# First raw-Bass version of the conditional channel mix plus gated low-rank FFN, pipelined over two row tiles per step with split float32r matmuls

A Trainium2 kernel in raw Bass, reviewed for correctness before it was run.

## The reference

~~~python
import numpy as np
import jax
import jax.numpy as jnp
def _softmax(x, axis=-1):
    return jax.nn.softmax(x, axis=axis)
def _gelu(x):
    return jax.nn.gelu(x, approximate=True)
def _silu(x):
    return jax.nn.silu(x)
def _sigmoid(x):
    return jax.nn.sigmoid(x)
def _layernorm(x, axis=-1, eps=1e-05):
    m = jnp.mean(x, axis=axis, keepdims=True)
    v = jnp.var(x, axis=axis, keepdims=True)
    return (x - m) / jnp.sqrt(v + eps)
def _scatter_add(tgt, idx, src, axis=0):
    return tgt.at[idx].add(src)
def _segment_sum(src, seg, n):
    return jax.ops.segment_sum(src, seg, n)
kernel_name = 'mk_adaln_ffn_d1_seqx_r8_55236c'
def setup_inputs(seed: int=0):
    np.random.seed(seed)
    _w = jnp.asarray
    def _rec_inputs():
        import jax
        import jax.numpy as jnp
        _rk = jax.random.key(seed)
        x = -7.109e-05 + 0.9999 * jax.random.normal(jax.random.fold_in(_rk, 1), (128, 32, 512), jnp.float32)
        _lenS = 32 - jax.random.randint(jax.random.fold_in(_rk, 7), (128,), 0, max(1, 32 // 4) + 1, jnp.int32)
        _lenS2 = 32 - jax.random.randint(jax.random.fold_in(_rk, 8), (128,), 0, max(1, 32 // 4) + 1, jnp.int32)
        itok_B_0_15 = jax.random.randint(jax.random.fold_in(_rk, 11), (128,), 0, 16, jnp.int32)
        return (x, itok_B_0_15)
    x, itok_B_0_15 = _rec_inputs()
    def _L0_cond_setup():
        import jax, jax.numpy as jnp
        import numpy as np
        B, C, T = (64, 32, 512)
        S, D = (16, 32)
        key = jax.random.key(seed)
        k1, k2, k3 = jax.random.split(key, 3)
        x = jax.random.normal(k1, (B, C, T), dtype=jnp.float32)
        condition = jax.random.randint(k2, (B,), 0, S, dtype=jnp.int64)
        bound = float(np.sqrt(6.0 / C))
        weights = jax.random.uniform(k3, (S, C, D), dtype=jnp.float32, minval=-bound, maxval=bound)
        return {'x': x, 'condition': condition, 'weights': weights}
    _L0_cond_all = _L0_cond_setup()
    _L0_cond_in = {k: v for k, v in _L0_cond_all.items() if k in ('weights',)}
    del _L0_cond_all
    def _L0_ffn_setup():
        import jax, jax.numpy as jnp
        import numpy as np
        C_CLAMP = 0.5
        EPS = 1e-06
        key = jax.random.key(seed)
        ks = jax.random.split(key, 6)
        B_, S, D, O, R, E = (4, 256, 512, 512, 16, 8)
        x = jax.random.normal(ks[0], (B_, S, D), dtype=jnp.float32)
        W = jax.random.normal(ks[1], (O, D), dtype=jnp.float32) * (1.0 / np.sqrt(D))
        b = jax.random.normal(ks[2], (O,), dtype=jnp.float32) * 0.01
        A = jax.random.normal(ks[3], (E, D, R), dtype=jnp.float32) * (1.0 / np.sqrt(D))
        Bm = jax.random.normal(ks[4], (E, R, O), dtype=jnp.float32) * (1.0 / np.sqrt(R))
        p_scores = jax.random.uniform(ks[5], (E,), dtype=jnp.float32)
        return {'x': x, 'W': W, 'b': b, 'A': A, 'B': Bm, 'p_scores': p_scores}
    _L0_ffn_all = _L0_ffn_setup()
    _L0_ffn_in = {k: v for k, v in _L0_ffn_all.items() if k in ('W', 'b', 'A', 'B', 'p_scores')}
    del _L0_ffn_all
    return {'x': x, 'itok_B_0_15': itok_B_0_15, 'L0_cond_weights': _L0_cond_in['weights'], 'L0_ffn_W': _L0_ffn_in['W'], 'L0_ffn_b': _L0_ffn_in['b'], 'L0_ffn_A': _L0_ffn_in['A'], 'L0_ffn_B': _L0_ffn_in['B'], 'L0_ffn_p_scores': _L0_ffn_in['p_scores']}
def reference(x, itok_B_0_15, L0_cond_weights, L0_ffn_W, L0_ffn_b, L0_ffn_A, L0_ffn_B, L0_ffn_p_scores):
    import jax
    import jax.numpy as jnp
    def _L0_cond_ref(x, condition, weights):
        import jax, jax.numpy as jnp
        import numpy as np
        B, C, T = (64, 32, 512)
        S, D = (16, 32)
        W = weights[condition]
        return jnp.einsum('bct,bcd->bdt', x, W)
    def _L0_ffn_ref(x, W, b, A, B, p_scores):
        import jax, jax.numpy as jnp
        import numpy as np
        C_CLAMP = 0.5
        EPS = 1e-06
        z = jnp.einsum('bsd,od->bso', x, W) + b
        u = jnp.einsum('bsd,edr->ebsr', x, A)
        m = jnp.einsum('ebsr,ero,e->bso', u, B, p_scores)
        norm_z = jnp.linalg.norm(z, axis=-1, keepdims=True)
        norm_m = jnp.linalg.norm(m, axis=-1, keepdims=True)
        gamma = jnp.minimum(C_CLAMP * norm_z / (norm_m + EPS), 1.0)
        return z + gamma * m
    x = x + _L0_ffn_ref(_L0_cond_ref(x, itok_B_0_15, L0_cond_weights), L0_ffn_W, L0_ffn_b, L0_ffn_A, L0_ffn_B, L0_ffn_p_scores)
    return x
_drawn_inputs = setup_inputs
def setup_inputs(seed=0):
    import zlib
    import numpy as np
    out = dict(_drawn_inputs(seed))
    spreads = {}
    factors = {'L0_ffn_b': 8.0}
    for name, (base, spread) in spreads.items():
        noise = np.random.default_rng([zlib.crc32(name.encode()), seed]).standard_normal(out[name].shape)
        drawn = base * np.exp(spread * noise) if base else spread * noise
        out[name] = jnp.asarray(drawn.astype(out[name].dtype))
    for name, factor in factors.items():
        out[name] = (out[name] * factor).astype(out[name].dtype)
    return out
~~~

## The kernel

A first version; none has passed the check yet.

The kernel fuses the per-batch channel mix, the dense product with bias, the eight-expert low-rank product, the norm-ratio gate and the residual into one pass over 4096 rows, 256 rows per step. Each matmul operand is split into a rounded float32r part and a float32r remainder, and three products of the parts stand in for one fp32 product. The mix weights for eight batches are gathered by index into a block-diagonal tile. The mix for step s+1 runs between the FFN products of step s, and five engines are kept in step by explicit semaphores.

~~~python
from contextlib import ExitStack
import concourse.bass as bass
from concourse import mybir
F32 = mybir.dt.float32
F32R = mybir.dt.float32r
I32 = mybir.dt.int32
ALU = mybir.AluOpType
ACT = mybir.ActivationFunctionType
P = 128
TILES = 2
CLAMP = 0.5
EPS = 1e-6
def adaln_ffn(nc, x, cond, cond_w, w_t, bias, a_t, b_lora, p_scores, out):
    batches, chan, feat = x.shape
    nbatch = P // chan
    rows = batches * chan
    steps = rows // (P * TILES)
    K = feat // P
    O = w_t.shape[1]
    R = a_t.shape[1]
    experts = p_scores.shape[0]
    assert O == feat and R == P and nbatch * chan == P and steps % 2 == 0 and steps >= 4
    x_rows = x.rearrange("b c t -> (b c) t")
    out_rows = out.rearrange("b c t -> (b c) t")
    mix_rows = cond_w.rearrange("s c d -> (s c) d")
    with ExitStack() as ctx:
        def sb(name, shape, dt=F32):
            return ctx.enter_context(nc.sbuf_tensor(name, shape, dt))
        def psum(name, shape):
            return ctx.enter_context(nc.psum_tensor(name, shape, F32))
        def sem(name):
            return ctx.enter_context(nc.semaphore(name))
        def slots(make, name, n, *a):
            return [make(f"{name}{i}", *a) for i in range(n)]
        w_raw = sb("w_raw", [P, K, O])
        w_hi = sb("w_hi", [P, K, O], F32R)
        w_lo = sb("w_lo", [P, K, O], F32R)
        a_raw = sb("a_raw", [P, K, R])
        a_hi = sb("a_hi", [P, K, R], F32R)
        a_lo = sb("a_lo", [P, K, R], F32R)
        b_raw = sb("b_raw", [P, O])
        b_scaled = sb("b_scaled", [P, O])
        b_hi = sb("b_hi", [P, O], F32R)
        b_lo = sb("b_lo", [P, O], F32R)
        p_col = sb("p_col", [P, 1])
        bias_all = sb("bias_all", [P, O])
        cond_row = sb("cond_row", [1, batches], I32)
        mix_raw = slots(sb, "mix_raw", 2, [P, TILES * P])
        mix_hi = sb("mix_hi", [P, TILES * P], F32R)
        mix_lo = sb("mix_lo", [P, TILES * P], F32R)
        x_raw = [slots(sb, f"x_raw{par}_", TILES, [P, feat]) for par in range(2)]
        x_hi = slots(sb, "x_hi", TILES, [P, feat], F32R)
        x_lo = slots(sb, "x_lo", TILES, [P, feat], F32R)
        ht_hi = sb("ht_hi", [P, K, TILES * P], F32R)
        ht_lo = sb("ht_lo", [P, K, TILES * P], F32R)
        ut_hi = sb("ut_hi", [P, TILES * P], F32R)
        ut_lo = sb("ut_lo", [P, TILES * P], F32R)
        z_sb = slots(sb, "z_sb", TILES, [P, O])
        resid = slots(sb, "resid", TILES, [P, O])
        out_sb = slots(sb, "out_sb", TILES, [P, O])
        z_squares = slots(sb, "z_squares", TILES, [P, O])
        m_squares = slots(sb, "m_squares", TILES, [P, O])
        sumsq = slots(sb, "sumsq", TILES, [P, 2])
        norms = slots(sb, "norms", TILES, [P, 2])
        gam = slots(sb, "gam", TILES, [P, 3])
        h_ps = slots(psum, "h_ps", TILES, [P, K, P])
        z_ps = slots(psum, "z_ps", TILES, [P, O])
        m_ps = slots(psum, "m_ps", TILES, [P, O])
        u_ps = psum("u_ps", [P, TILES * P])
        cond_in = sem("cond_in")
        w_in = slots(sem, "w_in", K)
        a_in = sem("a_in")
        b_in = sem("b_in")
        p_in = sem("p_in")
        bias_in = sem("bias_in")
        mix_in = slots(sem, "mix_in", 2)
        x_in = [slots(sem, f"x_in{par}_", TILES) for par in range(2)]
        stored = slots(sem, "stored", TILES)
        mix_zeroed = sem("mix_zeroed")
        w_hi_done = sem("w_hi_done")
        w_lo_done = sem("w_lo_done")
        a_hi_done = sem("a_hi_done")
        a_lo_done = sem("a_lo_done")
        b_scaled_done = sem("b_scaled_done")
        b_hi_done = sem("b_hi_done")
        b_lo_done = sem("b_lo_done")
        x_hi_done = slots(sem, "x_hi_done", TILES)
        x_lo_done = slots(sem, "x_lo_done", TILES)
        mix_hi_done = sem("mix_hi_done")
        mix_lo_done = sem("mix_lo_done")
        h_done = slots(sem, "h_done", TILES)
        ht_hi_done = slots(sem, "ht_hi_done", TILES)
        ht_lo_done = slots(sem, "ht_lo_done", TILES)
        z_done = slots(sem, "z_done", TILES)
        z_biased = slots(sem, "z_biased", TILES)
        z_squared = slots(sem, "z_squared", TILES)
        resid_done = slots(sem, "resid_done", TILES)
        u_done = sem("u_done")
        ut_hi_done = sem("ut_hi_done")
        ut_lo_done = sem("ut_lo_done")
        m_done = slots(sem, "m_done", TILES)
        m_squared = slots(sem, "m_squared", TILES)
        norms_done = slots(sem, "norms_done", TILES)
        gam_part = slots(sem, "gam_part", TILES)
        gam_clamped = slots(sem, "gam_clamped", TILES)
        out_done = slots(sem, "out_done", TILES)
        block = ctx.enter_context(nc.Block())
        def pairs(eng, step):
            with eng.Fori(0, steps // 2 - 1) as pair:
                for par in range(2):
                    step(2 * pair + par, pair, par, True, True)
            last = steps // 2 - 1
            for par in range(2):
                step(2 * last + par, last, par, par == 0, False)
        @block.sync
        def _(sp):
            def load_x(s, par, j):
                sp.dma_start(x_raw[par][j][:, :], x_rows[bass.ds((s * TILES + j) * P, P), :])\
                    .then_inc(x_in[par][j], 16)
            def load_mix(s, par):
                for n in range(TILES * nbatch):
                    lo = n % nbatch * chan
                    which = sp.value_load(cond_row[0:1, bass.ds(s * TILES * nbatch + n, 1)],
                                          min_val=0, max_val=cond_w.shape[0] - 1)
                    sp.dma_start(mix_raw[par][lo:lo + chan, n * chan:(n + 1) * chan],
                                 mix_rows[bass.ds(which * chan, chan), :]).then_inc(mix_in[par], 16)
            sp.dma_start(cond_row[:, :], cond.rearrange("(a b) -> a b", a=1)).then_inc(cond_in, 16)
            for j in range(TILES):
                load_x(0, 0, j)
            sp.wait_ge(cond_in, 16)
            sp.wait_ge(mix_zeroed, 2)
            load_mix(0, 0)
            for j in range(TILES):
                load_x(1, 1, j)
            load_mix(1, 1)
            def step(s, pair, par, has_next, has_after_next):
                if has_after_next:
                    sp.wait_ge(mix_hi_done, s + 1)
                    sp.wait_ge(mix_lo_done, s + 1)
                    load_mix(s + 2, par)
                    for j in range(TILES):
                        sp.wait_ge(resid_done[j], s + 1)
                        load_x(s + 2, par, j)
                for j in range(TILES):
                    sp.wait_ge(out_done[j], s + 1)
                    sp.dma_start(out_rows[bass.ds((s * TILES + j) * P, P), :], out_sb[j][:, :])\
                        .then_inc(stored[j], 16)
            pairs(sp, step)
            for j in range(TILES):
                sp.wait_ge(stored[j], 16 * steps)
        @block.gpsimd
        def _(pool):
            for par in range(2):
                nc.gpsimd.memset(mix_raw[par][:, :], 0.0).then_inc(mix_zeroed, 1)
            def step(s, pair, par, has_next, has_after_next):
                for j in range(TILES):
                    pool.wait_ge(z_biased[j], s + 1)
                    pool.wait_ge(out_done[j], s)
                    pool.wait_ge(x_in[par][j], 16 * pair + 16)
                    nc.gpsimd.tensor_tensor(resid[j][:, :], z_sb[j][:, :], x_raw[par][j][:, :], ALU.add)\
                        .then_inc(resid_done[j], 1)
            pairs(pool, step)
        @block.scalar
        def _(act):
            act.dma_start(w_raw[:, 0, :], w_t[0:P, :]).then_inc(w_in[0], 16)
            act.dma_start(w_raw[:, 1, :], w_t[P:2 * P, :]).then_inc(w_in[1], 16)
            act.dma_start(a_raw[:, :, :], a_t.rearrange("(k p) r -> p k r", p=P)).then_inc(a_in, 16)
            for k in range(2, K):
                act.dma_start(w_raw[:, k, :], w_t[k * P:(k + 1) * P, :]).then_inc(w_in[k], 16)
            act.dma_start(b_raw[:, :], b_lora).then_inc(b_in, 16)
            with nc.allow_non_contiguous_dma(reason="one score for each partition, once"):
                act.dma_start(p_col[:, :], p_scores.rearrange("(e a) -> e a", a=1)
                              .unsqueeze(1).to_broadcast([experts, P // experts, 1])).then_inc(p_in, 16)
            act.dma_start(bias_all[:, :], bias.rearrange("(a o) -> a o", a=1).to_broadcast([P, O]))\
                .then_inc(bias_in, 16)
            def split_mix(par, pair):
                act.wait_ge(mix_in[par], 16 * TILES * nbatch * (pair + 1))
                nc.scalar.copy(mix_hi[:, :], mix_raw[par][:, :]).then_inc(mix_hi_done, 1)
            def split_x(j, par, pair):
                act.wait_ge(x_in[par][j], 16 * pair + 16)
                nc.scalar.copy(x_hi[j][:, :], x_raw[par][j][:, :]).then_inc(x_hi_done[j], 1)
            def split_ht(j, s):
                act.wait_ge(h_done[j], s + 1)
                nc.scalar.copy(ht_hi[:, :, j * P:(j + 1) * P], h_ps[j][:, :, :]).then_inc(ht_hi_done[j], 1)
            split_x(0, 0, 0)
            split_mix(0, 0)
            split_x(1, 0, 0)
            for k in range(K):
                act.wait_ge(w_in[k], 16)
                nc.scalar.copy(w_hi[:, k, :], w_raw[:, k, :]).then_inc(w_hi_done, 1)
                if k == 0:
                    split_ht(0, 0)
                if k == 1:
                    split_ht(1, 0)
                if k == 2:
                    act.wait_ge(a_in, 16)
                    nc.scalar.copy(a_hi[:, :, :], a_raw[:, :, :]).then_inc(a_hi_done, 1)
            act.wait_ge(b_scaled_done, 1)
            nc.scalar.copy(b_hi[:, :], b_scaled[:, :]).then_inc(b_hi_done, 1)
            def step(s, pair, par, has_next, has_after_next):
                nxt = 1 - par
                nxt_pair = pair + par
                if has_next:
                    for j in range(TILES):
                        act.wait_ge(h_done[j], s + 1)
                    split_x(0, nxt, nxt_pair)
                    split_mix(nxt, nxt_pair)
                    split_x(1, nxt, nxt_pair)
                def square_z(j):
                    act.wait_ge(z_biased[j], s + 1)
                    act.wait_ge(out_done[j], s)
                    nc.scalar.activation(z_squares[j][:, :], z_sb[j][:, :], ACT.Square,
                                         accum_out=sumsq[j][:, 0:1]).then_inc(z_squared[j], 1)
                def square_m(j):
                    act.wait_ge(m_done[j], s + 1)
                    nc.scalar.activation(m_squares[j][:, :], m_ps[j][:, :], ACT.Square,
                                         accum_out=sumsq[j][:, 1:2]).then_inc(m_squared[j], 1)
                def norms_of(j):
                    act.wait_ge(z_squared[j], s + 1)
                    act.wait_ge(m_squared[j], s + 1)
                    nc.scalar.activation(norms[j][:, :], sumsq[j][:, :], ACT.Sqrt).then_inc(norms_done[j], 1)
                square_z(0)
                act.wait_ge(u_done, s + 1)
                nc.scalar.copy(ut_hi[:, :], u_ps[:, :]).then_inc(ut_hi_done, 1)
                if has_next:
                    split_ht(0, s + 1)
                square_z(1)
                square_m(0)
                norms_of(0)
                if has_next:
                    split_ht(1, s + 1)
                square_m(1)
                norms_of(1)
            pairs(act, step)
        @block.vector
        def _(dve):
            def split_mix(s, par):
                dve.wait_ge(mix_hi_done, s + 1)
                nc.vector.tensor_tensor(mix_lo[:, :], mix_raw[par][:, :], mix_hi[:, :].bitcast(F32),
                                        ALU.subtract).then_inc(mix_lo_done, 1)
            def split_x(j, s, par):
                dve.wait_ge(x_hi_done[j], s + 1)
                nc.vector.tensor_tensor(x_lo[j][:, :], x_raw[par][j][:, :], x_hi[j][:, :].bitcast(F32),
                                        ALU.subtract).then_inc(x_lo_done[j], 1)
            def split_ht(j, s):
                dve.wait_ge(ht_hi_done[j], s + 1)
                at = slice(j * P, (j + 1) * P)
                nc.vector.tensor_tensor(ht_lo[:, :, at], h_ps[j][:, :, :], ht_hi[:, :, at].bitcast(F32),
                                        ALU.subtract).then_inc(ht_lo_done[j], 1)
            split_x(0, 0, 0)
            split_mix(0, 0)
            split_x(1, 0, 0)
            for k in range(K):
                dve.wait_ge(w_hi_done, k + 1)
                nc.vector.tensor_tensor(w_lo[:, k, :], w_raw[:, k, :], w_hi[:, k, :].bitcast(F32),
                                        ALU.subtract).then_inc(w_lo_done, 1)
                if k == 0:
                    split_ht(0, 0)
                if k == 1:
                    split_ht(1, 0)
                if k == 2:
                    dve.wait_ge(a_hi_done, 1)
                    nc.vector.tensor_tensor(a_lo[:, :, :], a_raw[:, :, :], a_hi[:, :, :].bitcast(F32),
                                            ALU.subtract).then_inc(a_lo_done, 1)
            dve.wait_ge(b_in, 16)
            dve.wait_ge(p_in, 16)
            nc.vector.tensor_scalar(b_scaled[:, :], b_raw[:, :], p_col[:, 0:1], None, ALU.mult)\
                .then_inc(b_scaled_done, 1)
            dve.wait_ge(b_hi_done, 1)
            nc.vector.tensor_tensor(b_lo[:, :], b_scaled[:, :], b_hi[:, :].bitcast(F32), ALU.subtract)\
                .then_inc(b_lo_done, 1)
            dve.wait_ge(bias_in, 16)
            def step(s, pair, par, has_next, has_after_next):
                nxt = 1 - par
                def add_bias(j):
                    dve.wait_ge(z_done[j], s + 1)
                    dve.wait_ge(z_squared[j], s)
                    dve.wait_ge(resid_done[j], s)
                    nc.vector.tensor_tensor(z_sb[j][:, :], z_ps[j][:, :], bias_all[:, :], ALU.add)\
                        .then_inc(z_biased[j], 1)
                def output(j):
                    dve.wait_ge(norms_done[j], s + 1)
                    nc.vector.tensor_scalar(gam[j][:, 0:1], norms[j][:, 1:2], EPS, None, ALU.add)\
                        .then_inc(gam_part[j], 1)
                    dve.wait_ge(gam_part[j], 3 * s + 1)
                    nc.vector.reciprocal(gam[j][:, 1:2], gam[j][:, 0:1]).then_inc(gam_part[j], 1)
                    dve.wait_ge(gam_part[j], 3 * s + 2)
                    nc.vector.scalar_tensor_tensor(out=gam[j][:, 2:3], in0=norms[j][:, 0:1], scalar=CLAMP,
                                                   in1=gam[j][:, 1:2], op0=ALU.mult, op1=ALU.mult)\
                        .then_inc(gam_part[j], 1)
                    dve.wait_ge(gam_part[j], 3 * s + 3)
                    nc.vector.tensor_scalar(gam[j][:, 0:1], gam[j][:, 2:3], 1.0, None, ALU.min)\
                        .then_inc(gam_clamped[j], 1)
                    dve.wait_ge(gam_clamped[j], s + 1)
                    dve.wait_ge(resid_done[j], s + 1)
                    dve.wait_ge(stored[j], 16 * s)
                    nc.vector.scalar_tensor_tensor(out=out_sb[j][:, :], in0=m_ps[j][:, :],
                                                   scalar=gam[j][:, 0:1], in1=resid[j][:, :],
                                                   op0=ALU.mult, op1=ALU.add).then_inc(out_done[j], 1)
                if has_next:
                    split_x(0, s + 1, nxt)
                    split_mix(s + 1, nxt)
                add_bias(0)
                dve.wait_ge(ut_hi_done, s + 1)
                nc.vector.tensor_tensor(ut_lo[:, :], u_ps[:, :], ut_hi[:, :].bitcast(F32), ALU.subtract)\
                    .then_inc(ut_lo_done, 1)
                if has_next:
                    split_ht(0, s + 1)
                    split_x(1, s + 1, nxt)
                add_bias(1)
                output(0)
                if has_next:
                    split_ht(1, s + 1)
                output(1)
            pairs(dve, step)
        @block.tensor
        def _(pe):
            def mix_channels(j, s):
                pe.wait_ge(x_hi_done[j], s + 1)
                pe.wait_ge(x_lo_done[j], s + 1)
                pe.wait_ge(mix_hi_done, s + 1)
                pe.wait_ge(mix_lo_done, s + 1)
                cols = slice(j * P, (j + 1) * P)
                for k in range(K):
                    at = slice(k * P, (k + 1) * P)
                    nc.tensor.matmul(h_ps[j][:, k, :], x_hi[j][:, at], mix_hi[:, cols], start=True, stop=False)
                    nc.tensor.matmul(h_ps[j][:, k, :], x_hi[j][:, at], mix_lo[:, cols], start=False, stop=False)
                    last = nc.tensor.matmul(h_ps[j][:, k, :], x_lo[j][:, at], mix_hi[:, cols],
                                            start=False, stop=True)
                last.then_inc(h_done[j], 1)
            for j in range(TILES):
                mix_channels(j, 0)
            def step(s, pair, par, has_next, has_after_next):
                def product_z(j):
                    pe.wait_ge(ht_hi_done[j], s + 1)
                    pe.wait_ge(ht_lo_done[j], s + 1)
                    pe.wait_ge(z_biased[j], s)
                    rows_j = slice(j * P, (j + 1) * P)
                    for k in range(K):
                        pe.wait_ge(w_lo_done, k + 1)
                        nc.tensor.matmul(z_ps[j][:, :], ht_hi[:, k, rows_j], w_hi[:, k, :],
                                         start=(k == 0), stop=False)
                        nc.tensor.matmul(z_ps[j][:, :], ht_hi[:, k, rows_j], w_lo[:, k, :],
                                         start=False, stop=False)
                        last = nc.tensor.matmul(z_ps[j][:, :], ht_lo[:, k, rows_j], w_hi[:, k, :],
                                                start=False, stop=(k == K - 1))
                    last.then_inc(z_done[j], 1)
                def product_u():
                    pe.wait_ge(ht_hi_done[1], s + 1)
                    pe.wait_ge(ht_lo_done[1], s + 1)
                    pe.wait_ge(a_lo_done, 1)
                    for k in range(K):
                        nc.tensor.matmul(u_ps[:, :], a_hi[:, k, :], ht_hi[:, k, :], start=(k == 0), stop=False)
                        nc.tensor.matmul(u_ps[:, :], a_hi[:, k, :], ht_lo[:, k, :], start=False, stop=False)
                        last = nc.tensor.matmul(u_ps[:, :], a_lo[:, k, :], ht_hi[:, k, :],
                                                start=False, stop=(k == K - 1))
                    last.then_inc(u_done, 1)
                def product_m(j):
                    pe.wait_ge(ut_hi_done, s + 1)
                    pe.wait_ge(ut_lo_done, s + 1)
                    pe.wait_ge(b_lo_done, 1)
                    pe.wait_ge(out_done[j], s)
                    rows_j = slice(j * P, (j + 1) * P)
                    nc.tensor.matmul(m_ps[j][:, :], ut_hi[:, rows_j], b_hi[:, :], start=True, stop=False)
                    nc.tensor.matmul(m_ps[j][:, :], ut_hi[:, rows_j], b_lo[:, :], start=False, stop=False)
                    nc.tensor.matmul(m_ps[j][:, :], ut_lo[:, rows_j], b_hi[:, :], start=False, stop=True)\
                        .then_inc(m_done[j], 1)
                product_z(0)
                product_u()
                if has_next:
                    mix_channels(0, s + 1)
                product_z(1)
                product_m(0)
                if has_next:
                    mix_channels(1, s + 1)
                product_m(1)
            pairs(pe, step)
def kernel(x, itok_B_0_15, L0_cond_weights, L0_ffn_W, L0_ffn_b, L0_ffn_A, L0_ffn_B, L0_ffn_p_scores):
    import numpy as np
    import concourse.bacc as bacc
    from concourse.bass_utils import run_bass_kernel_spmd
    nc = bacc.Bacc("TRN2", target_bir_lowering=False, num_devices=1)
    feat = L0_ffn_W.shape[1]
    a = np.asarray(L0_ffn_A)
    b = np.asarray(L0_ffn_B)
    arrays = {
        "x": np.ascontiguousarray(x),
        "cond": np.ascontiguousarray(itok_B_0_15),
        "cond_w": np.ascontiguousarray(L0_cond_weights),
        "w_t": np.ascontiguousarray(np.asarray(L0_ffn_W).T),
        "bias": np.ascontiguousarray(L0_ffn_b),
        "a_t": np.ascontiguousarray(a.transpose(1, 0, 2).reshape(feat, -1)),
        "b_lora": np.ascontiguousarray(b.reshape(-1, b.shape[-1])),
        "p_scores": np.ascontiguousarray(L0_ffn_p_scores),
    }
    args = [nc.dram_tensor(f"in_{n}", v.shape, mybir.dt.from_np(v.dtype), kind="ExternalInput").ap()
            for n, v in arrays.items()]
    out = nc.dram_tensor("out_0", arrays["x"].shape, F32, kind="ExternalOutput").ap()
    adaln_ffn(nc, *args, out)
    r = run_bass_kernel_spmd(nc, [{f"in_{n}": v for n, v in arrays.items()}], core_ids=[0])
    return r.results[0]["out_0"]
~~~

## The check

The check is the build for the chip, then a run in the instruction-level simulator with its race detector on. The run must end, and the outputs must be finite and agree with the reference within bounds. The ways it can end:

A. it passes
B. a data race: two accesses to the same memory (SBUF, PSUM or DRAM) that nothing orders, a PSUM bank conflict among them
C. a semaphore race: a wait that different increments can meet, or an increment or clear that is not ordered with a wait and can change what the wait sees
D. deadlock or hang: instructions wait on each other for ever, whether the build finds the cycle, the simulator stops, or the run times out
E. NaN or inf turns up in an output or on the way
F. wrong values: finite, but they differ from the reference by more than the check allows
G. a read of memory that was never written or still holds another tile's data, or an access out of bounds
H. the build refuses the kernel: no space, an operand or instruction that the hardware rules do not allow, or a check of the builder such as low-precision accumulation
I. the chip stops the program with an error

## The review, before the run

Sizes: chan 32, nbatch 4, steps 16, K 4, R 128. The `Fori` runs pairs 0 to 6, and the last pair is unrolled. Loads cover steps 0 and 1 in the prologue and `s + 2` = 2 to 15 in the loop. The last row offset is 31·128 and the last `cond_row` index is 127, both in bounds.

**Space.** SBUF use is roughly 90 KiB per partition. PSUM holds six one-bank tensors and the half-bank `u_ps`, seven banks with none shared.

**`x_raw`.** The reload waits `resid_done[j] >= s + 1`. That follows `z_biased`, `z_done`, `ht_hi_done` and `h_done`, and PE passed `x_hi_done` and `x_lo_done` before that. All three readers are therefore finished.

**`mix_raw`.** The reload waits `mix_hi_done` and `mix_lo_done`. The memset is ordered by `sp.wait_ge(mix_zeroed, 2)`. Eight DMAs share `mix_in[par]`, but the wait is for the full 128·(pair+1), and the next eight start only after the split. No partial count can satisfy it.

**`x_hi`, `mix_hi`.** ACT waits both `h_done[j] >= s + 1` before any rewrite. PE's earlier `x_lo_done` and `mix_lo_done` waits cover DVE's reads. `nxt_pair = pair + par` is right for both parities.

**`h_ps`.** `mix_channels(0, s + 1)` follows `product_z(0)`, which waited `ht_hi_done` and `ht_lo_done`. `mix_channels(1, s + 1)` follows `product_z(1)`. Four `start=True` groups share a bank, but each closes before the next opens. As the Trainium skill's PSUM page says, such a start clears the bank's bits and leaves the data.

**`ht_hi`, `ht_lo`.** The rewrite waits `h_done[j] >= s + 2`. Those matmuls come after `product_u` and `product_z(j)` in PE order.

**`u_ps`, `ut_*`.** `product_u` follows the previous `product_m`, which waited `ut_hi_done` and `ut_lo_done`. The next `ut_hi` write waits `u_done`, behind the old `product_m`.

**`z_ps`, `z_sb`, `m_ps`.** These are guarded by `z_biased[j] >= s`, by `z_squared` with `resid_done >= s`, and by `out_done[j] >= s`. ACT and DVE never read one bank together: DVE waits `ht_hi_done`, `ut_hi_done` or `norms_done` first.

**`sumsq`, `norms`, `gam`.** Rewrites sit behind `out_done[j] >= s`. Every same-engine dependency has a wait, including `gam_part` at 3s+1, 3s+2 and 3s+3.

**`out_sb`.** DVE waits `stored[j] >= 16 * s`, with one store in flight for each j.

**Deadlock.** PE runs z0, u, mix0, z1, m0, mix1, m1. `mix1` needs `x_lo[1]`, which DVE makes after `split_ht(0)`; that needs only `mix0`. ACT's `square_z(1)` needs `add_bias(1)`, which DVE reaches before `output(0)`. SP waits `resid_done` and then `out_done`; neither depends on a later store. In the prologue, ACT and DVE walk the k loop in the same order. No cycle found.

**Layout.** Matmul gives `lhsT.T @ rhs`, so `h_ps` is [t, (b d)], z is [(b d), o], `ut` is [(e r), rows] and m is [(b d), o]. The host transposes agree, and scaling B by p per partition matches the einsum.

**Numerics.** Only the product of the two remainders is dropped, about fp32 level. Sqrt error is small against any plausible bound. Both norms are well away from zero.

**Engine rules.** Each DVE op takes at most one PSUM input, and GpSimd touches only SBUF. All tiles start at partition 0.

**Least trusted place.** The `p_col` load has a `[128, 1]` destination and a source from `.to_broadcast([experts, P // experts, 1])`, shape [8, 16, 1]. The counts agree (128), the shapes do not. A strict shape check would refuse it. Splitting the destination's partitions over two dims would break the rule on the Trainium skill's DMA page that the partition comes from dim 0 only. Kept as two separate patterns, it is correct. Next comes `value_load` with a loop-dependent `bass.ds`, another builder question. Neither contradicts a rule shown.

Chances: A 0.62, B 0.06, C 0.03, D 0.03, E 0.02, F 0.04, G 0.04, H 0.15, I 0.01.

Forecast: A

## The result

The version passed the check.

## Why

The run ended and the outputs agreed, with no race reported. The orderings below come from the code; the slips named are not run.

**Mix tiles.** Eight loads share `mix_in[par]`. The split waits `16 * TILES * nbatch * (pair + 1)`, which is 128 for each pair. The next eight loads of that parity are issued only after `mix_hi_done` and `mix_lo_done` reach `s + 1`, so only all eight completions can make up the sum. A wait of `16 * (pair + 1)` could pass on a few completions while blocks were still landing.

The off-diagonal blocks are zeroed once and stay zero. The loads write only `mix_raw[par][lo:lo + chan, n * chan:(n + 1) * chan]` with `lo = n % nbatch * chan`. `sp.wait_ge(mix_zeroed, 2)` covers both memsets. A wait of 1 would leave the second memset unordered with the loads of step 1.

**`x_raw`.** Scalar, Vector and GpSimd all read it. The reload waits `resid_done[j]` at `s + 1`. That increment is GpSimd's own read finishing, and it comes after `z_biased` and, behind that, both splits. Waiting on `x_lo_done` instead would let the load overwrite rows GpSimd still had to add.

**`out_sb`.** `dve.wait_ge(stored[j], 16 * s)` is the only wait on Vector ahead of the rewrite in step s that sees the store of step s - 1 finish. SP waits for stores only at the end. Without the line, a rewrite would race the store's read.

**The `gam` chain.** Each op after the first reads what the one before it on the same engine wrote; the first reads Scalar's `norms`. `gam_part` rises three times a step, so its waits are `3 * s + 1`, `3 * s + 2` and `3 * s + 3`. Had the last been `s + 3`, step 1 would wait for 4, which the first op of that step already meets, instead of 6.

**PSUM banks.** Scalar and Vector both read `h_ps`, `u_ps` and `m_ps`. Vector first waits `ht_hi_done`, `ut_hi_done` or `norms_done`, each raised after Scalar's read. PE rewrites `h_ps` only after `product_z` waited `ht_hi_done` and `ht_lo_done`. The four groups in one `h_ps` bank run one after another, so a later `start=True` finds no group open.

**Progress.** Vector runs `add_bias(1)` before `output(0)`; Scalar runs `square_z(1)` before `norms_of(0)`. Suppose Vector had `output(0)` first and `add_bias(1)` after. `output(0)` would wait for `norms_done[0]`. Scalar would be held earlier, at `square_z(1)`, by `z_biased[1]`, which the later `add_bias(1)` raises. The two would stop.

**The `p_col` load.** Source [8, 16, 1] runs in the order e·16 + r, the row order of `b_lora`. The build took the differing shapes. The pass gives no sign of wrong placement.

**Not settled.** Several waits are doubled. For example, Scalar's `h_done` waits at the head of a step repeat waits already made in `split_ht` of the step before. The pass does not tell which waits could go. It shows neither the margin to the check's bounds nor how much the three-product split contributes.

## On a chip

A simulator pass leaves open the chip's accuracy in `ACT.Sqrt` and in rounding to `F32R`. The ScalarE page of the Trainium skill gives sqrt a loose generation budget of 65536 ULP and a measured maximum of 58 ULP on [1,2); nothing shown covers the rounding. The run time on a chip is likewise not shown.

## The review in hindsight

The forecast of A was right. What decided it was going through the buffers one by one and naming the wait that frees each, with counts where a semaphore is shared: "the wait is for the full 128·(pair+1), and the next eight start only after the split".

The place named as least trusted, the `p_col` load, was judged correct on two grounds: equal element counts and two separate patterns. It was the first of the two builder questions the review named, with 0.15 on H, and the build accepted it.

There are small gaps. `resid` was never taken as a buffer of its own; `pool.wait_ge(out_done[j], s)` names its last read, and the `z_biased[j]` wait before it already covers that read, since Vector runs `add_bias(j)` after the previous step's `output(j)`. The review checked that the memset precedes the loads, but not that no later load touches the zero blocks. "Sqrt error is small against any plausible bound" was asserted without a bound in view. It also left the semaphores uncounted: the declarations add up to 60, against the 256 on the core, of which some are reserved.

## What to carry to other kernels

In a hand-synchronised pipeline, list every reader of a buffer and check that the wait before its reuse can pass only after all of them have finished, a store or a third engine included. When several DMAs share one semaphore, wait for the sum of all of them and issue the next group only after that wait has passed. When one semaphore rises several times a trip, multiply the trip number by that count in every wait. Compare the order of work across all the engines before moving a wait earlier.
